# Edge-row gathering in a three-round graph kernel: the register-driven row path is dropped, the gather ring is resized, and a one-time spill area extends the directly multiplied opening steps

A Trainium2 kernel in raw Bass, reviewed for correctness before it was run.

## The reference

~~~python
import numpy as np
import jax
import jax.numpy as jnp
def _softmax(x, axis=-1):
    return jax.nn.softmax(x, axis=axis)
def _gelu(x):
    return jax.nn.gelu(x, approximate=True)
def _silu(x):
    return jax.nn.silu(x)
def _sigmoid(x):
    return jax.nn.sigmoid(x)
def _layernorm(x, axis=-1, eps=1e-05):
    m = jnp.mean(x, axis=axis, keepdims=True)
    v = jnp.var(x, axis=axis, keepdims=True)
    return (x - m) / jnp.sqrt(v + eps)
def _scatter_add(tgt, idx, src, axis=0):
    return tgt.at[idx].add(src)
def _segment_sum(src, seg, n):
    return jax.ops.segment_sum(src, seg, n)
kernel_name = 'mk_gnn_resnorm_d2_gnn_r16_6e7d3a'
def setup_inputs(seed: int=0):
    np.random.seed(seed)
    _w = jnp.asarray
    def _rec_inputs():
        import jax
        import jax.numpy as jnp
        _gk = jax.random.key(seed)
        x = -0.0006008 + 1.001 * jax.random.normal(jax.random.fold_in(_gk, 1), (6250, 256), jnp.float32)
        src = jax.random.randint(jax.random.fold_in(_gk, 2), (100000,), 0, 6250, jnp.int32)
        dst = jnp.minimum((6250 * jax.random.uniform(jax.random.fold_in(_gk, 3), (100000,)) ** 2.0).astype(jnp.int32), 99999)
        _o = jnp.argsort(dst, stable=True)
        src = src[_o]
        dst = dst[_o]
        edge_attr_64 = -9.77346e-05 + 0.999888 * jax.random.normal(jax.random.fold_in(_gk, 12), (100000, 64), jnp.float32)
        return (x, src, dst, edge_attr_64)
    x, src, dst, edge_attr_64 = _rec_inputs()
    def _L0_gnn_setup():
        import jax, jax.numpy as jnp
        import numpy as np
        N_NODES = 625
        N_EDGES = 20000
        D = 256
        key = jax.random.key(seed)
        k1, k2, k3, k4, k5 = jax.random.split(key, 5)
        x = jax.random.normal(k1, (N_NODES, D), dtype=jnp.float32)
        src = jax.random.randint(k2, (N_EDGES,), 0, N_NODES, dtype=jnp.int32)
        dst = jax.random.randint(k3, (N_EDGES,), 0, N_NODES, dtype=jnp.int32)
        s = 1.0 / np.sqrt(D)
        theta_w = jax.random.uniform(k4, (D, D), jnp.float32, -s, s)
        theta_b = jnp.zeros((D,), jnp.float32)
        phi_w = jax.random.uniform(k5, (D, D), jnp.float32, -s, s)
        phi_b = jnp.zeros((D,), jnp.float32)
        return {'x': x, 'src': src, 'dst': dst, 'theta_w': theta_w, 'theta_b': theta_b, 'phi_w': phi_w, 'phi_b': phi_b}
    _L0_gnn_all = _L0_gnn_setup()
    _L0_gnn_in = {k: v for k, v in _L0_gnn_all.items() if k in ('theta_w', 'theta_b', 'phi_w', 'phi_b')}
    del _L0_gnn_all
    def _L1_gnn_setup():
        import jax, jax.numpy as jnp
        import numpy as np
        N_NODES = 3125
        N_EDGES = 50000
        FEAT = 256
        EDIM = 64
        OUT = 256
        key = jax.random.key(seed)
        ks = jax.random.split(key, 12)
        s_in = 1.0 / np.sqrt(FEAT)
        s_u = 1.0 / np.sqrt(OUT + EDIM)
        s_ro = 1.0 / np.sqrt(OUT)
        return {'x': jax.random.normal(ks[0], (N_NODES, FEAT), jnp.float32), 'he': jax.random.normal(ks[1], (N_EDGES, EDIM), jnp.float32), 'src': jax.random.randint(ks[2], (N_EDGES,), 0, N_NODES, jnp.int32), 'dst': jax.random.randint(ks[3], (N_EDGES,), 0, N_NODES, jnp.int32), 'W_in': jax.random.normal(ks[4], (FEAT, OUT), jnp.float32) * s_in, 'b_in': jnp.zeros((OUT,), jnp.float32), 'W_u0': jax.random.normal(ks[5], (OUT + EDIM, OUT), jnp.float32) * s_u, 'b_u0': jnp.zeros((OUT,), jnp.float32), 'W_u1': jax.random.normal(ks[6], (OUT + EDIM, OUT), jnp.float32) * s_u, 'b_u1': jnp.zeros((OUT,), jnp.float32), 'W_ro': jax.random.normal(ks[7], (OUT, OUT), jnp.float32) * s_ro, 'b_ro': jnp.zeros((OUT,), jnp.float32)}
    _L1_gnn_all = _L1_gnn_setup()
    _L1_gnn_in = {k: v for k, v in _L1_gnn_all.items() if k in ('W_in', 'b_in', 'W_u0', 'b_u0', 'W_u1', 'b_u1', 'W_ro', 'b_ro')}
    del _L1_gnn_all
    return {'x': x, 'src': src, 'dst': dst, 'edge_attr_64': edge_attr_64, 'L0_gnn_theta_w': _L0_gnn_in['theta_w'], 'L0_gnn_theta_b': _L0_gnn_in['theta_b'], 'L0_gnn_phi_w': _L0_gnn_in['phi_w'], 'L0_gnn_phi_b': _L0_gnn_in['phi_b'], 'L1_gnn_W_in': _L1_gnn_in['W_in'], 'L1_gnn_b_in': _L1_gnn_in['b_in'], 'L1_gnn_W_u0': _L1_gnn_in['W_u0'], 'L1_gnn_b_u0': _L1_gnn_in['b_u0'], 'L1_gnn_W_u1': _L1_gnn_in['W_u1'], 'L1_gnn_b_u1': _L1_gnn_in['b_u1'], 'L1_gnn_W_ro': _L1_gnn_in['W_ro'], 'L1_gnn_b_ro': _L1_gnn_in['b_ro']}
def reference(x, src, dst, edge_attr_64, L0_gnn_theta_w, L0_gnn_theta_b, L0_gnn_phi_w, L0_gnn_phi_b, L1_gnn_W_in, L1_gnn_b_in, L1_gnn_W_u0, L1_gnn_b_u0, L1_gnn_W_u1, L1_gnn_b_u1, L1_gnn_W_ro, L1_gnn_b_ro):
    import jax
    import jax.numpy as jnp
    def _L0_gnn_ref(x, src, dst, theta_w, theta_b, phi_w, phi_b):
        import jax, jax.numpy as jnp
        import numpy as np
        N_NODES = 625
        N_EDGES = 20000
        D = 256
        x_src = x[src]
        x_dst = x[dst]
        theta_x = (x_dst - x_src) @ theta_w.T + theta_b
        phi_x = x_src @ phi_w.T + phi_b
        e = jax.nn.relu(theta_x + phi_x)
        out = jax.ops.segment_max(e, dst, num_segments=x.shape[0])
        return jnp.where(jnp.isfinite(out), out, 0.0)
    def _L1_gnn_ref(x, he, src, dst, W_in, b_in, W_u0, b_u0, W_u1, b_u1, W_ro, b_ro):
        import jax, jax.numpy as jnp
        import numpy as np
        N_NODES = 3125
        N_EDGES = 50000
        FEAT = 256
        EDIM = 64
        OUT = 256
        n = x.shape[0]
        hv = x @ W_in + b_in
        deg = jax.ops.segment_sum(jnp.ones_like(dst, jnp.float32), dst, num_segments=n)
        has_in = (deg > 0)[:, None]
        for W, b in ((W_u0, b_u0), (W_u1, b_u1)):
            m = jnp.concatenate([hv[src], he], axis=-1)
            m = jax.nn.relu(m @ W + b)
            msg = jax.ops.segment_max(m, dst, num_segments=n)
            hv = jnp.where(has_in, msg + hv, hv)
        return jax.nn.relu(hv @ W_ro + b_ro)
    x = _layernorm(x + _L0_gnn_ref(x, src, dst, L0_gnn_theta_w, L0_gnn_theta_b, L0_gnn_phi_w, L0_gnn_phi_b), axis=-1)
    x = _layernorm(x + _L1_gnn_ref(x, edge_attr_64, src, dst, L1_gnn_W_in, L1_gnn_b_in, L1_gnn_W_u0, L1_gnn_b_u0, L1_gnn_W_u1, L1_gnn_b_u1, L1_gnn_W_ro, L1_gnn_b_ro), axis=-1)
    return x
_drawn_inputs = setup_inputs
def setup_inputs(seed=0):
    import zlib
    import numpy as np
    out = dict(_drawn_inputs(seed))
    spreads = {'L0_gnn_theta_b': (0.0, 0.1),
     'L0_gnn_phi_b': (0.0, 0.1),
     'L1_gnn_b_in': (0.0, 0.1),
     'L1_gnn_b_u0': (0.0, 0.1),
     'L1_gnn_b_u1': (0.0, 0.338),
     'L1_gnn_b_ro': (0.0, 0.315)}
    factors = {}
    for name, (base, spread) in spreads.items():
        noise = np.random.default_rng([zlib.crc32(name.encode()), seed]).standard_normal(out[name].shape)
        drawn = base * np.exp(spread * noise) if base else spread * noise
        out[name] = jnp.asarray(drawn.astype(out[name].dtype))
    for name, factor in factors.items():
        out[name] = (out[name] * factor).astype(out[name].dtype)
    return out
~~~

## The kernel before

This version passed the check below.

Parts that the change does not touch are left out, as marked.

~~~python
import concourse.bass as bass
from concourse import mybir
from concourse.alu_op_type import AluOpType as ALU
from contextlib import ExitStack
P = 128
NODES, EDGES, D, ED = 6250, 100000, 256, 64
KH = D // P
BODY = 16
TURNS = -(-EDGES // (P * BODY))
STEPS = 2 * -(-EDGES // (2 * P))
STRIDE = TURNS * BODY
SLOTS = P * STEPS
GS = 2
GROUPS = STEPS // GS
G, H = 34, 24
SC = 8
SMALL_CHUNKS = 3
CHUNKS = -(-STEPS // SC)
NS = H // SC
HC = 8
HE_CHUNKS = -(-STEPS // HC)
NHE = 4
BANKS = 4
EDGE_BANKS = (3, 6, 6)
TILES = -(-NODES // P)
NPAD = TILES * P
NU = -(-TILES // 2)
ROUNDS = 3
EPS = 1e-5
LOWEST = -3.0e38
FAR = 1 << 20
NONE, SPARE = SLOTS, SLOTS + 1
ROW_BUFS, UNIT_BUFS = 8, 4
XT_FIRST, XT_UNITS = 4, 3
RAW = G
LATE_AT = (360, 720)
LATE = 4
LATE_ROWS = 16
CONV, NEXT0, NEXT1, OUT = range(4)
LATE_TURN = 3
WEIGHTS_AT = (LATE_TURN + 1) * BODY
FIRST_X_CHUNK = 20
assert TURNS == TILES and STRIDE % SC == 0 and H % SC == 0 and G % GS == 0 and STRIDE % HC == 0 and HC % GS == 0 and SC % GS == 0
assert STEPS % GS == 0 and BODY // 2 < STEPS - (TURNS - 1) * BODY <= BODY and GS == 2
def gnn_kernel(nc, a):
    f32, bf16, i32 = mybir.dt.float32, mybir.dt.bfloat16, mybir.dt.int32
    ACT = mybir.ActivationFunctionType
    tables = [nc.dram_tensor(f"table{r}", [NPAD, D], f32, kind="Internal").ap() for r in range(ROUNDS)]
    runs = nc.dram_tensor("runs", [SPARE + P, D], f32, kind="Internal").ap()
    runs_by_part = runs[0:SLOTS, :].rearrange("(p t) f -> p t f", p=P)
    x1T = nc.dram_tensor("x1T", [P, TILES * D], f32, kind="Internal").ap()
    msgT = nc.dram_tensor("msgT", [P, TILES * D], f32, kind="Internal").ap()
    late_src = nc.dram_tensor("late_src", [len(LATE_AT), P * LATE], i32, kind="Internal").ap()
    halves = lambda w: w.rearrange("(h k) o -> k h o", h=KH)
    flat = lambda t: t.rearrange("p k f -> p (k f)")
    ctx = ExitStack()
    with ctx:
        def sb(name, shape, dt=f32):
            return ctx.enter_context(nc.sbuf_tensor(name, shape, dt))
        def sem(name):
            return ctx.enter_context(nc.semaphore(name))
        x_sb = sb("x_sb", [P, TILES, D])
        hv_sb = sb("hv_sb", [P, TILES, D])
        gath = sb("gath", [P, G, D])
        hist = sb("hist", [P, H, D])
        he_sb = sb("he_sb", [P, NHE, HC // 2 * P])
        src_sb = sb("src_sb", [P, STEPS], i32)
        dst_f = sb("dst_f", [P, STEPS + 1])
        lift = sb("lift", [P, STEPS])
        end_row = sb("end_row", [P, TILES], i32)
        fix_from = sb("fix_from", [P, 1], i32)
        fix_to = sb("fix_to", [P, 1], i32)
        fix_rows = sb("fix_rows", [P, D])
        late_sb = sb("late_sb", [P, LATE, D])
        fix_T = sb("fix_T", [P, KH, P])
        joins_lift = sb("joins_lift", [P, P])
        w_theta = sb("w_theta", [P, KH, D])
        w_n1 = sb("w_n1", [P, KH, D])
        w_ro = sb("w_ro", [P, KH, D])
        w_in_n0 = sb("w_in_n0", [P, KH, D])
        w_in_n1 = sb("w_in_n1", [P, KH, D])
        w_in_ro = sb("w_in_ro", [P, KH, D])
        w_e = [sb(f"w_e{r}", [P, 2 * D]) for r in range(2)]
# ... lines 84 to 111 left out
        b_add, none_row = x_sb[:, 22, :], x_sb[0:1, 23, :]
        b_in_cols = x_sb[:, 24, :].rearrange("p (h k) -> p h k", h=KH)
        lastrow, lastrow_i = x_sb[:, 25, 0:P], x_sb[:, 26, 0:P].bitcast(i32)
        dst_i = flat(scratch(27, 4))[:, 0:STEPS].bitcast(i32)
        def unit(u):
            return 2 * u, min(2 * u + 2, TILES)
        def slots(ring, first, bufs, u):
            at = first + 2 * (u % bufs)
            lo, hi = unit(u)
            return ring[:, at:at + hi - lo, :]
        xT_tiles = lambda u: hv_sb[:, unit(u)[0]:unit(u)[1], :]
        xT_parts = [(u, u + 1) for u in range(XT_FIRST)]
        xT_parts += [(u, min(u + XT_UNITS, NU)) for u in range(XT_FIRST, NU, XT_UNITS)]
        raw_T = lambda n: back_T[:, n % 2 * 2:n % 2 * 2 + 2, :]
        rows = lambda u: slots(gath, 0, ROW_BUFS, u)
        outs = lambda u: slots(gath, 2 * ROW_BUFS, UNIT_BUFS, u)
        turned = lambda u: slots(hist, 0, UNIT_BUFS, u)
        staged = lambda u: slots(hist, 2 * UNIT_BUFS, UNIT_BUFS, u)
        assert 2 * (ROW_BUFS + UNIT_BUFS) <= G and 4 * UNIT_BUFS <= H
        edge_ps = ctx.enter_context(nc.psum_tensor("edge_ps", [P, max(EDGE_BANKS), 2 * D], f32))
        side_ps = ctx.enter_context(nc.psum_tensor("side_ps", [P, 2, 2 * D], f32))
        wide = lambda u: (unit(u)[1] - unit(u)[0]) * D
        product_ps = lambda u: edge_ps[:, u % BANKS, 0:wide(u)]
        turned_ps = lambda u: edge_ps[:, BANKS + u % 4, 0:wide(u)] if u % 4 < 2 else side_ps[:, u % 4 - 2, 0:wide(u)]
        query_ps = edge_ps[:, BANKS:BANKS + 2, :].rearrange("p b f -> p (b f)")
        back_ps = side_ps[:, 0, 0:D]
# ... lines 138 to 146 left out
        x_loaded = sem("x_loaded")
        none_written = sem("none_written")
        consts_made = sem("consts_made")
        setup_step = sem("setup_step")
        weights_mult = sem("weights_mult")
        xT_landed = [sem(f"xT_landed{b}") for b in range(len(xT_parts))]
        first_src = sem("first_src")
        raw_turned = sem("raw_turned")
        raw_out = sem("raw_out")
        staged_written = [sem(f"staged_written{b}") for b in range(UNIT_BUFS)]
        turned_written = [sem(f"turned_written{b}") for b in range(UNIT_BUFS)]
        out_written = [sem(f"out_written{b}") for b in range(UNIT_BUFS)]
        gathered = [sem(f"gathered{q}") for q in range(G // 2)]
        he_loaded = [sem(f"he_loaded{c}") for c in range(NHE)]
        group_summed = sem("group_summed")
        state_done = sem("state_done")
        stored = [sem(f"stored{c}") for c in range(NS)]
        query = sem("query")
        dst_rows = sem("dst_rows")
        back_loaded = [sem(f"back_loaded{b}") for b in range(4)]
        back_product = sem("back_product")
        back_kept = sem("back_kept")
        late_listed = sem("late_listed")
        late_landed = [sem(f"late_landed{n}") for n in range(ROUNDS * len(LATE_AT))]
        fix_turned = sem("fix_turned")
        fix_scanned = sem("fix_scanned")
        fix_back = sem("fix_back")
        fix_read = sem("fix_read")
        fix_joined = sem("fix_joined")
        fix_written = sem("fix_written")
        row_landed = [sem(f"row_landed{b}") for b in range(ROW_BUFS)]
        summed = sem("summed")
        aggregated = sem("aggregated")
# ... lines 180 to 186 left out
        def landed(r, u):
            here = [16 * (hi - lo) for lo, hi in map(unit, range(u % ROW_BUFS, NU, ROW_BUFS))]
            return r * sum(here) + sum(here[:u // ROW_BUFS + 1])
        def pieces(c):
            lo, hi = c * SC, min((c + 1) * SC, STEPS)
            step = GS if c >= CHUNKS - SMALL_CHUNKS else SC
            return [(t, min(t + step, hi)) for t in range(lo, hi, step)]
        def stores(n):
            return sum(len(pieces(m % CHUNKS)) for m in range(n % NS, n + 1, NS))
        def groups_to(s):
            return s // STRIDE * GROUPS + min(s % STRIDE // GS + 1, GROUPS)
        def late_group(t):
            return next((n for n, first in enumerate(LATE_AT) if first <= t < first + LATE), None)
        def by_pool(t):
            return t < STEPS and late_group(t) is None
        def pairs_in_slot(s):
            return sum(by_pool(2 * q % STRIDE) for q in range(s // 2 % (G // 2), s // 2 + 1, G // 2))
        def edge_rows(s):
            n = late_group(s % STRIDE)
            if n is not None:
                return late_sb[:, s % STRIDE - LATE_AT[n]:s % STRIDE - LATE_AT[n] + 2, :]
            return gath[:, s % G:s % G + 2, :]
        def uses(n, u):
            return n * len(range(u % UNIT_BUFS, NU, UNIT_BUFS)) + u // UNIT_BUFS
        def all_written(sems, n):
            return [(sems[b], 16 * uses(n, b)) for b in range(UNIT_BUFS)]
        conv_loads = [(w_theta[:, :, :], halves(a["theta_wT"])), (w_phi, halves(a["phi_wT"]))]
        edge_loads = [
            (src_sb[:, RAW:], a["src"][:, RAW:]), (dst_i, a["dst"]),
        ]
        edge_bits = [
# ... lines 218 to 229 left out
        CLEARS = 3
        setup_at = {}
        BACKS = ROUNDS * TILES
        def first_feed(n):
            return max(0, n - TILES) if n <= 2 * TILES else 2 * n - 3 * TILES
        def feeds(n):
            return range(first_feed(n), first_feed(n + 1))
        def fed_tile(f):
            return TILES + f if f < TILES else (3 * TILES + f) // 2
        def back_tiles(r, i):
            if r == 0 and i < 2 * (LATE_TURN + 2):
                return range(max(0, 2 * (i - LATE_TURN - 2)), max(0, 2 * (i - LATE_TURN - 1)))
            return range(i, i + 1)
        block = ctx.enter_context(nc.Block())
        @block.vector
        def _(dve):
            V = nc.vector
            after = V.drain
            def reached(name, ins):
                ins.then_inc(setup_step, 1)
                setup_at[name] = len(setup_at) + 1
            V.memset(next_i[:, :], FAR).then_inc(cleared, 1)
            V.memset(w_e[0][:, :], 0.0).then_inc(cleared, 1)
            V.memset(w_e[1][:, :], 0.0).then_inc(cleared, 1)
            reached("none row", V.memset(none_row, LOWEST))
            dve.wait_ge(conv_loaded, 16 * len(conv_loads))
            reached("conv weights", V.tensor_tensor(w_diff, w_phi, w_theta[:, :, :], ALU.subtract))
            V.memset(hist[:, H - 1, :], 0.0)
# ... lines 258 to 261 left out
            for n in range(3):
                V.tensor_scalar(row_is[:, n:n + 1], part_no[:, :], float(n), None, ALU.is_equal)
            dve.wait_ge(edges_loaded, 16 * len(edge_loads))
            dve.wait_ge(bits_loaded, 16 * len(edge_bits))
            V.tensor_copy(dst_f[:, 0:STEPS], dst_i)
            V.tensor_scalar(dst_f[:, STEPS:], part_no[:, :], float(STEPS), None, ALU.mult)
# ... lines 268 to 282 left out
            def pick_rows(along):
# ... lines 284 to 286 left out
                V.scalar_tensor_tensor(onehot[:, :], along, bounds[:, 1:2], above, ALU.is_lt,
                                       ALU.mult).then_inc(query, 1)
            def find_ends(q, nodes, at, by):
                dve.wait_ge(dst_rows, q + 1)
                V.tensor_scalar(junk[:, :], query_ps[:, 0:STEPS], nodes, 0.0, ALU.is_le, ALU.add,
# ... lines 292 to 301 left out
                V.tensor_scalar(bounds[:, :], bounds[:, :], by, None, ALU.subtract)
                V.tensor_scalar(node_no[:, :], node_no[:, :], by, None, ALU.add).then_inc(query, 1)
            pick_rows(lastrow)
            find_ends(0, dst_f[:, STEPS - 1:STEPS], at_end[:, 0:1], 0.0)
# ... lines 306 to 314 left out
            def bias_columns():
                dve.wait_ge(w_loaded, 16 * len(weight_loads))
                for h in range(KH):
                    last = V.tensor_copy(b_in_cols[:, h, :], b_in_col[:, h:h + 1].to_broadcast([P, P]))
# ... lines 319 to 342 left out
            def edge_maxima(r):
                for t in range(STEPS):
                    s = r * STRIDE + t
                    if s == 0:
                        for written, n in all_written(staged_written, 1):
                            dve.wait_ge(written, n)
                    if r == 0 and t == WEIGHTS_AT:
                        weights_and_biases()
                    if r == 0 and t % BODY == 0:
                        pick_rows(col_no[:, :])
                    if s % SC == 0 and s >= H:
                        dve.wait_ge(stored[s // SC % NS], 16 * stores(s // SC - NS))
                    if s % GS == 0:
                        dve.wait_ge(group_summed, groups_to(s))
                    V.drain()
                    edges = edge_bank(r, t)[:, t % 2 * D:(t % 2 + 1) * D]
                    state = V.scalar_tensor_tensor(hist[:, s % H, :], hist[:, (s - 1) % H, :], lift[:, t:t + 1], edges,
                                                   ALU.add, ALU.max)
                    if s % GS == GS - 1:
                        state.then_inc(state_done, 1)
                    if r == 0 and t % BODY == BODY // 2 - 1:
                        i = t // BODY
                        find_ends(i + 1, node_no[:, 0:1], end_row[:, i:i + 1], float(P))
                        if i == LATE_TURN:
                            bias_columns()
            def join_runs(r):
                dve.wait_ge(fix_turned, r + 1)
                for h in range(KH):
                    V.tensor_tensor_scan(fix_T[:, h, :], joins_lift[:, :], join_ps[0][:, h * P:(h + 1) * P], 0.0,
                                         ALU.add, ALU.max).then_inc(fix_scanned, 1)
                dve.wait_ge(fix_back, r + 1)
                dve.wait_ge(fix_read, 16 * (r + 1))
                V.tensor_tensor(fix_rows[:, :], join_ps[1], fix_rows[:, :], ALU.max).then_inc(fix_joined, 1)
            def norm_units(n, to_sum, add):
                for u in range(NU + 1):
# ... lines 378 to 406 left out
            def stage_with_base(u):
                lo, hi = unit(u)
                dve.wait_ge(product, 2 * NU + u + 1)
                if uses(2, u):
                    dve.wait_ge(staged_written[u % UNIT_BUFS], 16 * uses(2, u))
                V.tensor_tensor(flat(staged(u)), product_ps(u), flat(hv_sb[:, lo:hi, :]), ALU.add).then_inc(product_out, 1)
            def add_base(u, y):
# ... lines 414 to 433 left out
        def _(sp):
            sp.dma_start(src_sb[:, 0:RAW], a["src"][:, 0:RAW]).then_inc(first_src, 16)
            for to, of in conv_loads:
                sp.dma_start(to, of).then_inc(conv_loaded, 16)
            for to, of in edge_loads:
                sp.dma_start(to, of).then_inc(edges_loaded, 16)
            def write_table(r, u):
                lo, hi = unit(u)
                sp.wait_ge(product_out, r * NU + u + 1)
                sp.dma_start(tables[r][lo * P:hi * P, :].rearrange("(k p) f -> p k f", p=P),
                             staged(u)).then_inc(staged_written[u % UNIT_BUFS], 16)
            def write_turned(r, u):
                lo, hi = unit(u)
                sp.wait_ge(turned_out, r * NU + u + 1)
                sp.dma_start((x1T, msgT)[r][:, lo * D:hi * D], flat(turned(u))).then_inc(turned_written[u % UNIT_BUFS], 16)
            late_regs = [nc.sync.alloc_register(f"late_reg{k}") for k in range(LATE_ROWS)]
            def late_rows(r, c):
                for n, first in enumerate(LATE_AT):
                    batches = P * LATE // LATE_ROWS
                    i = c - (first // SC - 2 - batches)
                    if not 0 <= i < batches:
                        continue
                    if i == 0 and n == 0:
                        sp.wait_ge(late_listed, 16 * len(LATE_AT))
                        for written, m in all_written(staged_written, r + 1):
                            sp.wait_ge(written, m)
                    if i == 0 and r + n > 0:
                        before = (r, n - 1) if n > 0 else (r - 1, len(LATE_AT) - 1)
                        sp.wait_ge(group_summed, groups_to(before[0] * STRIDE + LATE_AT[before[1]] + LATE - 1))
                    nc.sync.load(late_regs, late_src[n:n + 1, i * LATE_ROWS:(i + 1) * LATE_ROWS])
                    for k, reg in enumerate(late_regs):
                        p, t = divmod(i * LATE_ROWS + k, LATE)
                        row = nc.sync.snap(reg, min_val=0, max_val=NPAD - 1)
                        sp.dma_start(late_sb[p:p + 1, t, :], tables[r][bass.DynSlice(row, 1), :]
                                     ).then_inc(late_landed[r * len(LATE_AT) + n], 16)
            def store_runs(r):
                for c in range(CHUNKS):
                    late_rows(r, c)
                    if r == 0 and 0 <= c - FIRST_X_CHUNK < TILES:
                        i = c - FIRST_X_CHUNK
                        if i == 0:
                            sp.wait_ge(setup_step, setup_at["all"])
                            sp.wait_ge(none_written, 16)
                        sp.dma_start(x_sb[:, i, :], a["x"][i * P:(i + 1) * P, :]).then_inc(x_loaded, 16)
                    n = r * CHUNKS + c
                    for t, end in pieces(c):
                        s = r * STRIDE + t
                        sp.wait_ge(state_done, groups_to(r * STRIDE + end - 1))
                        sp.dma_start(runs_by_part[:, t:end, :], hist[:, s % H:s % H + end - t, :]
                                     ).then_inc(stored[n % NS], 16)
            def write_out(u):
                lo, hi = unit(u)
                sp.wait_ge(normed, NU + u + 1)
                if hi < TILES:
                    sp.dma_start(a["out"][lo * P:hi * P, :].rearrange("(k p) f -> p k f", p=P),
                                 outs(u)).then_inc(out_written[u % UNIT_BUFS], 16)
                else:
                    left = NODES - lo * P
                    sp.dma_start(a["out"][lo * P:NODES, :], outs(u)[0:left, 0, :]).then_inc(out_written[u % UNIT_BUFS], 16)
            for n, first in enumerate(LATE_AT):
                with nc.allow_non_contiguous_dma("small layouts"):
                    sp.dma_start(late_src[n:n + 1, :].rearrange("o (p k) -> (o p) k", k=LATE), a["src"][:, first:first + LATE]
                                 ).then_inc(late_listed, 16)
            for u in range(NU):
                write_table(0, u)
            sp.wait_ge(setup_step, setup_at["none row"])
            sp.dma_start(runs[NONE:NONE + 1, :], none_row).then_inc(none_written, 16)
            store_runs(0)
            for u in range(NU + 1):
                if u < NU:
                    write_turned(0, u)
                if u > 0:
# ... lines 506 to 515 left out
            for written, n in all_written(out_written, 1):
                sp.wait_ge(written, n)
        @block.gpsimd
        def _(pool):
            nc.gpsimd.iota(col_no[:, :], [[1, P]], base=0, channel_multiplier=0,
                           allow_small_or_imprecise_dtypes=True).then_inc(consts_made, 1)
            nc.gpsimd.iota(part_no[:, :], [[0, 1]], base=0, channel_multiplier=1,
                           allow_small_or_imprecise_dtypes=True).then_inc(consts_made, 1)
            pool.wait_ge(cleared, 1)
            for to, of in edge_bits:
                with nc.allow_non_contiguous_dma("small layouts"):
                    pool.dma_start(to, of).then_inc(bits_loaded, 16)
            def gather_edges(r):
                for t in filter(by_pool, range(STEPS)):
                    s = r * STRIDE + t
                    if s % GS == 0 and s >= G:
                        pool.wait_ge(group_summed, groups_to(s - G))
                    if s == RAW:
                        pool.wait_ge(edges_loaded, 16 * len(edge_loads))
                        for written, n in all_written(staged_written, 1):
                            pool.wait_ge(written, n)
                    pool.indirect_dma_start(gath[:, s % G, :], None, a["x"] if s < RAW else tables[r],
                                            bass.IndirectOffsetOnAxis(src_sb[:, t:t + 1], 0)
                                            ).then_inc(gathered[s % G // 2], 16)
            def join_partitions(r):
                for n in range((r + 1) * CHUNKS - NS, (r + 1) * CHUNKS):
                    pool.wait_ge(stored[n % NS], 16 * stores(n))
                if r == 0:
                    pool.wait_ge(setup_step, setup_at["rows to fix"])
                pool.indirect_dma_start(fix_rows[:, :], None, runs[0:SLOTS, :],
                                        bass.IndirectOffsetOnAxis(fix_from[:, 0:1], 0)).then_inc(fix_read, 16)
                pool.wait_ge(fix_joined, r + 1)
                pool.indirect_dma_start(runs, bass.IndirectOffsetOnAxis(fix_to[:, 0:1], 0), fix_rows[:, :],
                                        None).then_inc(fix_written, 16)
            def gather_maxima(r):
                pool.wait_ge(fix_written, 16 * (r + 1))
                if r == 0:
                    pool.wait_ge(none_written, 16)
                    pool.wait_ge(query, 2 * (TILES + 1))
                for u in range(NU):
                    lo, hi = unit(u)
                    if u >= ROW_BUFS and r == 0:
                        pool.wait_ge(normed, u - ROW_BUFS + 1)
                    elif u >= ROW_BUFS:
                        pool.wait_ge(tile_turned, r * NU + u - ROW_BUFS + 1)
                    for k in range(hi - lo):
                        pool.indirect_dma_start(rows(u)[:, k, :], None, runs[0:SPARE, :],
                                                bass.IndirectOffsetOnAxis(end_row[:, lo + k:lo + k + 1], 0)
                                                ).then_inc(row_landed[u % ROW_BUFS], 16)
            for r in range(ROUNDS):
                if r == 0:
                    pool.wait_ge(first_src, 16)
                else:
                    for written, n in all_written(staged_written, r + 1):
                        pool.wait_ge(written, n)
                    for written, n in all_written(turned_written, r):
                        pool.wait_ge(written, n)
                gather_edges(r)
                join_partitions(r)
                gather_maxima(r)
        @block.scalar
        def _(act):
            A = nc.scalar
            def stage(r, u):
                act.wait_ge(product, r * NU + u + 1)
                if uses(r, u):
                    act.wait_ge(staged_written[u % UNIT_BUFS], 16 * uses(r, u))
                A.copy(flat(staged(u)), product_ps(u)).then_inc(product_out, 1)
            def load_he(r, c):
                n = (r - 1) * HE_CHUNKS + c
                if n >= NHE:
                    act.wait_ge(group_summed, groups_to(STRIDE + (n - NHE + 1) * HC - 1))
                lo, hi = c * HC // 2 * P, min((c + 1) * HC, STEPS) // 2 * P
                act.dma_start(he_sb[:, n % NHE, 0:hi - lo], a["he"][:, lo:hi]).then_inc(he_loaded[n % NHE], 16)
# ... lines 590 to 625 left out
            def deviations(n, u):
                lo, hi = unit(u)
                at = u % UNIT_BUFS
                act.wait_ge(aggregated, n * NU + u + 1)
                A.activation(std[:, at, :], mv[:, at, :, 1], ACT.Sqrt, bias=eps_col[:, 0:1]).then_inc(std_ready, 1)
            def normalise(n, u, to, of):
                lo, hi = unit(u)
# ... lines 633 to 643 left out
            for n in range(RAW // 2):
                act.wait_ge(raw_turned, n + 1)
                if n >= 2:
                    act.wait_ge(group_summed, n - 1)
                A.copy(flat(raw_T(n)), raw_ps(n)).then_inc(raw_out, 1)
            act.wait_ge(cleared, CLEARS)
# ... lines 650 to 663 left out
            for written, n in all_written(staged_written, 2):
                act.wait_ge(written, n)
            first_he(1)
            for written, n in all_written(turned_written, 1):
                act.wait_ge(written, n)
            feed_edges(1)
            for u in range(NU):
# ... lines 671 to 673 left out
            for written, n in all_written(turned_written, 2):
                act.wait_ge(written, n)
            feed_edges(2)
            for u in range(NU + 3):
# ... lines 678 to 687 left out
        def _(pe):
            T = nc.tensor
            def linear(to, lefts, rights, bias=None):
                terms = [(left[:, h * P:(h + 1) * P], right[:, h, :]) for left, right in zip(lefts, rights) for h in range(KH)]
                for m, (left, right) in enumerate(terms):
# ... lines 693 to 696 left out
            def pick(q):
                pe.wait_ge(query, 2 * q + 1)
                for lo, hi in ((0, 2 * D), (2 * D, STEPS + 1)):
                    last = T.matmul(query_ps[:, lo:hi], onehot[:, :], dst_f[:, lo:hi], start=True, stop=True)
                last.then_inc(dst_rows, 1)
            def multiply(r, u, left, right, bias=None):
                if r == ROUNDS and u >= BANKS:
                    pe.wait_ge(summed, u - BANKS + 1)
                elif r * NU + u >= BANKS:
                    pe.wait_ge(product_out, r * NU + u - BANKS + 1)
                lo, hi = unit(u)
                for k in range(hi - lo):
                    last = linear(product_ps(u)[:, k * D:(k + 1) * D], [left[:, k, :]], [right], bias)
                last.then_inc(product, 1)
            def back(n):
                r = n // TILES
                if n == 0:
                    pe.wait_ge(setup_step, setup_at["all"])
                for f in feeds(n):
                    pe.wait_ge(back_loaded[f % 4], 16 * (f // 4 + 1))
                if n > 0:
                    pe.wait_ge(back_kept, n)
                lefts = [back_T[:, f % 4, :] for f in feeds(n)] if r > 0 else [hv_sb[:, n, :]]
                linear(back_ps, lefts, ((w_theta,), (w_in_n1,), (w_in_ro, w_ro))[r],
                       (CONV, NEXT1, OUT)[r]).then_inc(back_product, 1)
            def multiply_weights():
                pe.wait_ge(setup_step, setup_at["b_in columns"])
                rights = (w_n0, w_n1, w_ro)
                for n, w in enumerate(rights):
                    for m in range(KH):
                        for h in range(KH):
                            T.matmul(weights_ps[n][:, m * D:(m + 1) * D], w_inT[:, h, m * P:(m + 1) * P], w[:, h, :],
                                     start=(h == 0), stop=(h == KH - 1))
                for w, to in zip(rights, (edge_ps[:, 3, 0:D], edge_ps[:, 3, D:], side_ps[:, 1, 0:D])):
                    for h in range(KH):
                        last = T.matmul(to, b_in_cols[:, h, :], w[:, h, :], start=(h == 0), stop=(h == KH - 1))
                last.then_inc(weights_mult, 1)
            def turn_raw(n):
                pe.wait_ge(gathered[n], 2 * 16)
                if n >= 2:
                    pe.wait_ge(raw_out, n - 1)
                for k in range(2):
                    for h in range(KH):
                        last = T.transpose(raw_ps(n)[:, k * D + h * P:k * D + (h + 1) * P],
                                           gath[:, 2 * n + k, h * P:(h + 1) * P], ident[:, :])
                last.then_inc(raw_turned, 1)
            def multiply_raw(n):
                if n + 1 < RAW // 2:
                    turn_raw(n + 1)
                pe.wait_ge(raw_out, n + 1)
                for k in range(2):
                    last = linear(edge_bank(0, 2 * n)[:, k * D:(k + 1) * D], [raw_T(n)[:, k, :]], [w_diff])
                return last
            def wait_rows(s):
                r, t = divmod(s, STRIDE)
                n = late_group(t)
                if n is None:
                    pe.wait_ge(gathered[s % G // 2], 2 * 16 * pairs_in_slot(s))
                elif t == LATE_AT[n]:
                    pe.wait_ge(late_landed[r * len(LATE_AT) + n], 16 * P * LATE)
            def first_rows():
                turn_raw(0)
                for g in range(GROUPS):
                    turn_no, at = g // (BODY // GS), g % (BODY // GS) * GS
                    if g == 0:
                        pe.wait_ge(product_out, NU)
                    if g * GS >= 2 * EDGE_BANKS[0]:
                        pe.wait_ge(state_done, g - 2 * EDGE_BANKS[0] // GS + 1)
                    for t in range(g * GS, (g + 1) * GS, 2):
                        if t < RAW:
                            last = multiply_raw(t // 2)
                        else:
                            wait_rows(t)
                            last = T.matmul(edge_bank(0, t), ident[:, :], flat(edge_rows(t)), start=True, stop=True)
                    last.then_inc(group_summed, 1)
                    if at == GS:
                        pick(turn_no + 1)
                    if at == BODY // 4:
                        for t in back_tiles(0, turn_no):
                            back(t)
                    if turn_no == LATE_TURN and at == BODY // 2 + GS:
                        multiply_weights()
            def messages(r):
                for g in range(GROUPS):
                    c = (r - 1) * HE_CHUNKS + g * GS // HC
                    if g * GS % HC == 0:
                        pe.wait_ge(he_loaded[c % NHE], 16 * (c // NHE + 1))
                    if g * GS >= 2 * EDGE_BANKS[r]:
                        pe.wait_ge(state_done, r * GROUPS + g - 2 * EDGE_BANKS[r] // GS + 1)
                    for t in range(g * GS, (g + 1) * GS, 2):
                        s = r * STRIDE + t
                        bank = edge_bank(r, t)
                        at = s % HC // 2 * P
                        T.matmul(bank, he_sb[:, c % NHE, at:at + P], w_e[r - 1][:, :], start=True, stop=False)
                        wait_rows(s)
                        last = T.matmul(bank, ident[:, :], flat(edge_rows(s)), start=False, stop=True)
                    last.then_inc(group_summed, 1)
                    if g % (BODY // GS) == BODY // GS // 4:
                        back(r * TILES + g // (BODY // GS))
            def turn(r, u, of):
                if r * NU + u >= 4:
                    pe.wait_ge(turned_out, r * NU + u - 3)
                lo, hi = unit(u)
                for k in range(hi - lo):
# ... lines 801 to 803 left out
                last.then_inc(tile_turned, 1)
            pe.wait_ge(setup_step, setup_at["conv weights"])
            for u in range(NU):
                for n, (first, end) in enumerate(xT_parts):
                    if u == first:
                        pe.wait_ge(xT_landed[n], 16)
                multiply(0, u, xT_tiles(u), w_diff)
            pick(0)
            for r in range(ROUNDS):
                if r == 0:
                    first_rows()
                else:
                    pe.wait_ge(product_out, (r + 1) * NU)
                    messages(r)
                pe.wait_ge(state_done, (r + 1) * GROUPS)
                if r == 0:
                    pe.wait_ge(query, 2 * (TILES + 1))
                at = (r * STRIDE + STEPS - 1) % H
                for h in range(KH):
                    last = T.transpose(join_ps[0][:, h * P:(h + 1) * P], hist[:, at, h * P:(h + 1) * P], ident[:, :])
                last.then_inc(fix_turned, 1)
                pe.wait_ge(fix_scanned, KH * (r + 1))
                for h in range(KH):
                    last = T.transpose(join_ps[1][:, h * P:(h + 1) * P], fix_T[:, h, :], ident[:, :])
                last.then_inc(fix_back, 1)
                pe.wait_ge(fix_joined, r + 1)
                pe.wait_ge(back_kept, (r + 1) * TILES)
                for u in range(NU + 1):
                    if u < NU and r == 0:
                        lo, hi = unit(u)
                        pe.wait_ge(normed, u + 1)
                        turn(0, u, x_sb[:, lo:hi, :])
                    elif u < NU:
                        pe.wait_ge(row_landed[u % ROW_BUFS], landed(r, u))
                        turn(r, u, rows(u))
                    if u > 0:
                        pe.wait_ge(turned_out, r * NU + u)
                        multiply(r + 1, u - 1, turned(u - 1), (w_in_n0, w_n1, w_ro)[r], NEXT0 if r == 0 else None)
def kernel(x, src, dst, edge_attr_64, L0_gnn_theta_w, L0_gnn_theta_b, L0_gnn_phi_w, L0_gnn_phi_b, L1_gnn_W_in,
# ... lines 843 to 867 left out
    for name, v in arrays.items():
        v = np.ascontiguousarray(v)
        given[f"in_{name}"] = v
        aps[name] = nc.dram_tensor(f"in_{name}", v.shape, mybir.dt.from_np(v.dtype), kind="ExternalInput").ap()
    aps["out"] = nc.dram_tensor("out_nodes", [NODES, D], mybir.dt.float32, kind="ExternalOutput").ap()
# ... lines 873 to 875 left out
~~~

## The change

The change gives every edge-row gather to the pool queue and removes the path in which SP loaded row numbers into registers and fetched rows one at a time. The SBUF this frees enlarges the gather ring from 34 to 38 slots. Twelve further opening steps are gathered from the raw features into tiles of `x_sb` that are not yet needed, so 50 steps can start before the first table is written. Ring positions, semaphore counts and waits are remapped so that the spilled steps use no ring slot.

~~~diff
--- before.py
+++ after.py
@@ -11,9 +11,9 @@
 STRIDE = TURNS * BODY
 SLOTS = P * STEPS
 GS = 2
 GROUPS = STEPS // GS
-G, H = 34, 24
+G, H = 38, 24
 SC = 8
 SMALL_CHUNKS = 3
 CHUNKS = -(-STEPS // SC)
 NS = H // SC
@@ -31,16 +31,15 @@
 FAR = 1 << 20
 NONE, SPARE = SLOTS, SLOTS + 1
 ROW_BUFS, UNIT_BUFS = 8, 4
 XT_FIRST, XT_UNITS = 4, 3
-RAW = G
-LATE_AT = (360, 720)
-LATE = 4
-LATE_ROWS = 16
+SPILL, SPILL_TILE = 12, 32
+RAW = G + SPILL
 CONV, NEXT0, NEXT1, OUT = range(4)
-LATE_TURN = 3
-WEIGHTS_AT = (LATE_TURN + 1) * BODY
+EARLY_TURNS = 3
+WEIGHTS_AT = (EARLY_TURNS + 1) * BODY
 FIRST_X_CHUNK = 20
+assert SPILL % GS == 0 and SPILL_TILE + SPILL <= TILES
 assert TURNS == TILES and STRIDE % SC == 0 and H % SC == 0 and G % GS == 0 and STRIDE % HC == 0 and HC % GS == 0 and SC % GS == 0
 assert STEPS % GS == 0 and BODY // 2 < STEPS - (TURNS - 1) * BODY <= BODY and GS == 2
 def gnn_kernel(nc, a):
     f32, bf16, i32 = mybir.dt.float32, mybir.dt.bfloat16, mybir.dt.int32
@@ -49,9 +48,8 @@
     runs = nc.dram_tensor("runs", [SPARE + P, D], f32, kind="Internal").ap()
     runs_by_part = runs[0:SLOTS, :].rearrange("(p t) f -> p t f", p=P)
     x1T = nc.dram_tensor("x1T", [P, TILES * D], f32, kind="Internal").ap()
     msgT = nc.dram_tensor("msgT", [P, TILES * D], f32, kind="Internal").ap()
-    late_src = nc.dram_tensor("late_src", [len(LATE_AT), P * LATE], i32, kind="Internal").ap()
     halves = lambda w: w.rearrange("(h k) o -> k h o", h=KH)
     flat = lambda t: t.rearrange("p k f -> p (k f)")
     ctx = ExitStack()
     with ctx:
@@ -70,9 +68,8 @@
         end_row = sb("end_row", [P, TILES], i32)
         fix_from = sb("fix_from", [P, 1], i32)
         fix_to = sb("fix_to", [P, 1], i32)
         fix_rows = sb("fix_rows", [P, D])
-        late_sb = sb("late_sb", [P, LATE, D])
         fix_T = sb("fix_T", [P, KH, P])
         joins_lift = sb("joins_lift", [P, P])
         w_theta = sb("w_theta", [P, KH, D])
         w_n1 = sb("w_n1", [P, KH, D])
@@ -121,8 +118,9 @@
             return ring[:, at:at + hi - lo, :]
         xT_tiles = lambda u: hv_sb[:, unit(u)[0]:unit(u)[1], :]
         xT_parts = [(u, u + 1) for u in range(XT_FIRST)]
         xT_parts += [(u, min(u + XT_UNITS, NU)) for u in range(XT_FIRST, NU, XT_UNITS)]
+        spill = x_sb[:, SPILL_TILE:SPILL_TILE + SPILL, :]
         raw_T = lambda n: back_T[:, n % 2 * 2:n % 2 * 2 + 2, :]
         rows = lambda u: slots(gath, 0, ROW_BUFS, u)
         outs = lambda u: slots(gath, 2 * ROW_BUFS, UNIT_BUFS, u)
         turned = lambda u: slots(hist, 0, UNIT_BUFS, u)
@@ -152,8 +150,9 @@
         xT_landed = [sem(f"xT_landed{b}") for b in range(len(xT_parts))]
         first_src = sem("first_src")
         raw_turned = sem("raw_turned")
         raw_out = sem("raw_out")
+        spilled = [sem(f"spilled{q}") for q in range(SPILL // 2)]
         staged_written = [sem(f"staged_written{b}") for b in range(UNIT_BUFS)]
         turned_written = [sem(f"turned_written{b}") for b in range(UNIT_BUFS)]
         out_written = [sem(f"out_written{b}") for b in range(UNIT_BUFS)]
         gathered = [sem(f"gathered{q}") for q in range(G // 2)]
@@ -165,10 +164,8 @@
         dst_rows = sem("dst_rows")
         back_loaded = [sem(f"back_loaded{b}") for b in range(4)]
         back_product = sem("back_product")
         back_kept = sem("back_kept")
-        late_listed = sem("late_listed")
-        late_landed = [sem(f"late_landed{n}") for n in range(ROUNDS * len(LATE_AT))]
         fix_turned = sem("fix_turned")
         fix_scanned = sem("fix_scanned")
         fix_back = sem("fix_back")
         fix_read = sem("fix_read")
@@ -194,19 +191,25 @@
         def stores(n):
             return sum(len(pieces(m % CHUNKS)) for m in range(n % NS, n + 1, NS))
         def groups_to(s):
             return s // STRIDE * GROUPS + min(s % STRIDE // GS + 1, GROUPS)
-        def late_group(t):
-            return next((n for n, first in enumerate(LATE_AT) if first <= t < first + LATE), None)
-        def by_pool(t):
-            return t < STEPS and late_group(t) is None
+        def real(t):
+            return t < STEPS
+        def in_spill(s):
+            return G <= s < RAW
+        def ring_place(s):
+            return s if s < G else s - SPILL
         def pairs_in_slot(s):
-            return sum(by_pool(2 * q % STRIDE) for q in range(s // 2 % (G // 2), s // 2 + 1, G // 2))
+            at = ring_place(s) // 2
+            steps = [2 * q if 2 * q < G else 2 * q + SPILL for q in range(at % (G // 2), at + 1, G // 2)]
+            return sum(real(step % STRIDE) for step in steps)
+        def slot_filled(s):
+            return gathered[ring_place(s) % G // 2]
         def edge_rows(s):
-            n = late_group(s % STRIDE)
-            if n is not None:
-                return late_sb[:, s % STRIDE - LATE_AT[n]:s % STRIDE - LATE_AT[n] + 2, :]
-            return gath[:, s % G:s % G + 2, :]
+            if in_spill(s):
+                return spill[:, s - G:s - G + 2, :]
+            at = ring_place(s) % G
+            return gath[:, at:at + 2, :]
         def uses(n, u):
             return n * len(range(u % UNIT_BUFS, NU, UNIT_BUFS)) + u // UNIT_BUFS
         def all_written(sems, n):
             return [(sems[b], 16 * uses(n, b)) for b in range(UNIT_BUFS)]
@@ -236,10 +239,10 @@
             return range(first_feed(n), first_feed(n + 1))
         def fed_tile(f):
             return TILES + f if f < TILES else (3 * TILES + f) // 2
         def back_tiles(r, i):
-            if r == 0 and i < 2 * (LATE_TURN + 2):
-                return range(max(0, 2 * (i - LATE_TURN - 2)), max(0, 2 * (i - LATE_TURN - 1)))
+            if r == 0 and i < 2 * (EARLY_TURNS + 2):
+                return range(max(0, 2 * (i - EARLY_TURNS - 2)), max(0, 2 * (i - EARLY_TURNS - 1)))
             return range(i, i + 1)
         block = ctx.enter_context(nc.Block())
         @block.vector
         def _(dve):
@@ -362,9 +365,9 @@
                         state.then_inc(state_done, 1)
                     if r == 0 and t % BODY == BODY // 2 - 1:
                         i = t // BODY
                         find_ends(i + 1, node_no[:, 0:1], end_row[:, i:i + 1], float(P))
-                        if i == LATE_TURN:
+                        if i == EARLY_TURNS:
                             bias_columns()
             def join_runs(r):
                 dve.wait_ge(fix_turned, r + 1)
                 for h in range(KH):
@@ -445,31 +448,10 @@
             def write_turned(r, u):
                 lo, hi = unit(u)
                 sp.wait_ge(turned_out, r * NU + u + 1)
                 sp.dma_start((x1T, msgT)[r][:, lo * D:hi * D], flat(turned(u))).then_inc(turned_written[u % UNIT_BUFS], 16)
-            late_regs = [nc.sync.alloc_register(f"late_reg{k}") for k in range(LATE_ROWS)]
-            def late_rows(r, c):
-                for n, first in enumerate(LATE_AT):
-                    batches = P * LATE // LATE_ROWS
-                    i = c - (first // SC - 2 - batches)
-                    if not 0 <= i < batches:
-                        continue
-                    if i == 0 and n == 0:
-                        sp.wait_ge(late_listed, 16 * len(LATE_AT))
-                        for written, m in all_written(staged_written, r + 1):
-                            sp.wait_ge(written, m)
-                    if i == 0 and r + n > 0:
-                        before = (r, n - 1) if n > 0 else (r - 1, len(LATE_AT) - 1)
-                        sp.wait_ge(group_summed, groups_to(before[0] * STRIDE + LATE_AT[before[1]] + LATE - 1))
-                    nc.sync.load(late_regs, late_src[n:n + 1, i * LATE_ROWS:(i + 1) * LATE_ROWS])
-                    for k, reg in enumerate(late_regs):
-                        p, t = divmod(i * LATE_ROWS + k, LATE)
-                        row = nc.sync.snap(reg, min_val=0, max_val=NPAD - 1)
-                        sp.dma_start(late_sb[p:p + 1, t, :], tables[r][bass.DynSlice(row, 1), :]
-                                     ).then_inc(late_landed[r * len(LATE_AT) + n], 16)
             def store_runs(r):
                 for c in range(CHUNKS):
-                    late_rows(r, c)
                     if r == 0 and 0 <= c - FIRST_X_CHUNK < TILES:
                         i = c - FIRST_X_CHUNK
                         if i == 0:
                             sp.wait_ge(setup_step, setup_at["all"])
@@ -489,12 +471,8 @@
                                  outs(u)).then_inc(out_written[u % UNIT_BUFS], 16)
                 else:
                     left = NODES - lo * P
                     sp.dma_start(a["out"][lo * P:NODES, :], outs(u)[0:left, 0, :]).then_inc(out_written[u % UNIT_BUFS], 16)
-            for n, first in enumerate(LATE_AT):
-                with nc.allow_non_contiguous_dma("small layouts"):
-                    sp.dma_start(late_src[n:n + 1, :].rearrange("o (p k) -> (o p) k", k=LATE), a["src"][:, first:first + LATE]
-                                 ).then_inc(late_listed, 16)
             for u in range(NU):
                 write_table(0, u)
             sp.wait_ge(setup_step, setup_at["none row"])
             sp.dma_start(runs[NONE:NONE + 1, :], none_row).then_inc(none_written, 16)
@@ -525,19 +503,25 @@
             for to, of in edge_bits:
                 with nc.allow_non_contiguous_dma("small layouts"):
                     pool.dma_start(to, of).then_inc(bits_loaded, 16)
             def gather_edges(r):
-                for t in filter(by_pool, range(STEPS)):
+                for t in range(STEPS):
                     s = r * STRIDE + t
-                    if s % GS == 0 and s >= G:
-                        pool.wait_ge(group_summed, groups_to(s - G))
+                    if s % GS == 0 and s >= RAW:
+                        before = ring_place(s) - G
+                        pool.wait_ge(group_summed, groups_to(before if before < G else before + SPILL))
                     if s == RAW:
                         pool.wait_ge(edges_loaded, 16 * len(edge_loads))
                         for written, n in all_written(staged_written, 1):
                             pool.wait_ge(written, n)
-                    pool.indirect_dma_start(gath[:, s % G, :], None, a["x"] if s < RAW else tables[r],
-                                            bass.IndirectOffsetOnAxis(src_sb[:, t:t + 1], 0)
-                                            ).then_inc(gathered[s % G // 2], 16)
+                    if in_spill(s):
+                        pool.indirect_dma_start(spill[:, s - G, :], None, a["x"],
+                                                bass.IndirectOffsetOnAxis(src_sb[:, t:t + 1], 0)
+                                                ).then_inc(spilled[(s - G) // 2], 16)
+                    else:
+                        pool.indirect_dma_start(gath[:, ring_place(s) % G, :], None, a["x"] if s < RAW else tables[r],
+                                                bass.IndirectOffsetOnAxis(src_sb[:, t:t + 1], 0)
+                                                ).then_inc(slot_filled(s), 16)
             def join_partitions(r):
                 for n in range((r + 1) * CHUNKS - NS, (r + 1) * CHUNKS):
                     pool.wait_ge(stored[n % NS], 16 * stores(n))
                 if r == 0:
@@ -731,15 +715,18 @@
                     for h in range(KH):
                         last = T.matmul(to, b_in_cols[:, h, :], w[:, h, :], start=(h == 0), stop=(h == KH - 1))
                 last.then_inc(weights_mult, 1)
             def turn_raw(n):
-                pe.wait_ge(gathered[n], 2 * 16)
+                if in_spill(2 * n):
+                    pe.wait_ge(spilled[n - G // 2], 2 * 16)
+                else:
+                    pe.wait_ge(gathered[n], 2 * 16)
                 if n >= 2:
                     pe.wait_ge(raw_out, n - 1)
                 for k in range(2):
                     for h in range(KH):
                         last = T.transpose(raw_ps(n)[:, k * D + h * P:k * D + (h + 1) * P],
-                                           gath[:, 2 * n + k, h * P:(h + 1) * P], ident[:, :])
+                                           edge_rows(2 * n)[:, k, h * P:(h + 1) * P], ident[:, :])
                 last.then_inc(raw_turned, 1)
             def multiply_raw(n):
                 if n + 1 < RAW // 2:
                     turn_raw(n + 1)
@@ -747,14 +734,9 @@
                 for k in range(2):
                     last = linear(edge_bank(0, 2 * n)[:, k * D:(k + 1) * D], [raw_T(n)[:, k, :]], [w_diff])
                 return last
             def wait_rows(s):
-                r, t = divmod(s, STRIDE)
-                n = late_group(t)
-                if n is None:
-                    pe.wait_ge(gathered[s % G // 2], 2 * 16 * pairs_in_slot(s))
-                elif t == LATE_AT[n]:
-                    pe.wait_ge(late_landed[r * len(LATE_AT) + n], 16 * P * LATE)
+                pe.wait_ge(slot_filled(s), 2 * 16 * pairs_in_slot(s))
             def first_rows():
                 turn_raw(0)
                 for g in range(GROUPS):
                     turn_no, at = g // (BODY // GS), g % (BODY // GS) * GS
@@ -773,9 +755,9 @@
                         pick(turn_no + 1)
                     if at == BODY // 4:
                         for t in back_tiles(0, turn_no):
                             back(t)
-                    if turn_no == LATE_TURN and at == BODY // 2 + GS:
+                    if turn_no == EARLY_TURNS and at == BODY // 2 + GS:
                         multiply_weights()
             def messages(r):
                 for g in range(GROUPS):
                     c = (r - 1) * HE_CHUNKS + g * GS // HC
~~~

## The check

The check is the build for the chip, then a run in the instruction-level simulator with its race detector on. The run must end, and the outputs must be finite and agree with the reference within bounds. The ways it can end:

A. it passes
B. a data race: two accesses to the same memory (SBUF, PSUM or DRAM) that nothing orders, a PSUM bank conflict among them
C. a semaphore race: a wait that different increments can meet, or an increment or clear that is not ordered with a wait and can change what the wait sees
D. deadlock or hang: instructions wait on each other for ever, whether the build finds the cycle, the simulator stops, or the run times out
E. NaN or inf turns up in an output or on the way
F. wrong values: finite, but they differ from the reference by more than the check allows
G. a read of memory that was never written or still holds another tile's data, or an access out of bounds
H. the build refuses the kernel: no space, an operand or instruction that the hardware rules do not allow, or a check of the builder such as low-precision accumulation
I. the chip stops the program with an error

## The review, before the run

Constants: STEPS = 782, STRIDE = 784, GROUPS = 391, TILES = 49, G = 38, RAW = 50.

**Spill area, the riskiest new sharing.** `spill` is `x_sb` tiles 32..43.
- The visible early tenants of `x_sb` end with `scratch(27, 4)`, tiles 27..30. Earlier scratch definitions are not shown; the visible numbering ascends, so an overlap looks unlikely.
- The pool writes each pair once, and `turn_raw` waits `spilled[n - G // 2]` for 2*16, for n = 19..24. That covers both DMAs of a pair.
- SP overwrites these tiles with x at chunks 52..63. Before chunk 52 it has waited `state_done` for chunk 51, which is 208 groups.
- Every spill transpose is behind `raw_turned`, `raw_out`, then `group_summed` of at most 25, which DVE waits for before `state_done`. The reuse is ordered.

**Ring mapping.** Steps 0..37 take places 0..37, and step 50 onward takes place s-12.
- Parity is kept and G is even, so `gath[:, at:at + 2, :]` never wraps.
- Step 50 reuses slot 0 and waits `groups_to(0)` = 1. Step 87 has `before` = 37. Step 88 has `before` = 38, mapped back to step 50. All match the slot's previous tenant.
- `in_spill` takes the global s, so rounds 1 and 2 never enter the spill.

**Counts on `gathered`.** `pairs_in_slot` lists the places of the slot, maps each to its step and drops the absent pair 782/783 of each round.
- The pool adds 32 per real pair, and PE waits 32 times the count.
- For step 820, `before` is the missing step 782. `groups_to` clamps to 391, which is later than the true previous tenant, 744.
- The next increment on a slot therefore always follows PE's wait for the previous one, so no wait is ambiguous.

**Longer raw phase.** Raw groups are now 0..24.
- ACT's loop uses `RAW // 2` and waits `group_summed` n-1 before it reuses `raw_T`. PE waits `raw_out` n-1 before it reuses `raw_ps`.
- `multiply_weights` runs at g = 29, after PE has passed `raw_out` 25, so any bank it shares with `raw_ps` is drained.
- The first `back` in round 0 comes in turn 5. `back_T` has no feed until round 1, so `raw_T` still owns it.

**Deadlock.** The pool issues steps 38..49 with no wait. At step 50, besides the slot's own wait for count 1, whose gathers it has long issued, it waits only for loads and table writes, which precede `first_rows` and need no gather.
- DVE waits `w_loaded` at t = 55, in group 27. If ACT issues those loads after the raw loop, that loop needs PE only through g = 23. PE's `state_done` bound is g-2, so there is no cycle.
- `pick(3)` at g = 17 needs DVE only at t = 32.

**Removed SP waits.** `late_rows` waited on `staged_written`. The pool waits for the same writes before the gathers from each table, and DVE guards `hist` at s == 0 and later follows through `group_summed`. Nothing visible leaned on SP's copy of the wait.

**Space and indices.** `gath` grows by 4096 bytes per partition and `late_sb` frees 4096. Semaphores rise by one net, and the visible code uses roughly a hundred, under the 256 on the core that the Trainium skill's overview page gives, of which some are reserved. `src_sb[:, 0:RAW]` covers t < 50 under `first_src`, and `src_sb[:, RAW:]` is waited for at s == RAW. `edge_rows(2 * n)[:, k, ...]` slices a view as other code does.

**Numerics.** A raw step computes x times `w_diff`, the same product that the table holds, so sixteen more such steps change only rounding.

Least trusted: the unseen scratch definitions in `x_sb`, and the unseen ACT lines after the raw loop.

Chances: A 0.88, B 0.04, C 0.01, D 0.02, E 0.01, F 0.02, G 0.01, H 0.01, I 0.00.

Forecast: A

## The result

The version passed the check. It also gave the right result on a Trainium2 chip.

## Why

The version passed the simulator check and also gave the right result on a Trainium2 chip. What follows is why the risky places hold. The slips named were not run.

**Spill tiles.** `spill` lends tiles 32 to 43 of `x_sb` to steps 38 to 49. The pool fills each pair once, and PE waits for both gathers with `pe.wait_ge(spilled[n - G // 2], 2 * 16)`.

The later owner is SP's load into `x_sb[:, i, :]`, which reaches tile 32 at chunk 52. By then SP has passed `sp.wait_ge(state_done, groups_to(r * STRIDE + end - 1))` for chunk 51. That is `groups_to(415)` = 208, while the last spilled group is number 24 and is done at a count of 25. DVE counts a group in `state_done` only after its `group_summed`, so every spill read precedes the overwrite.

The tile choice matters. With `SPILL_TILE` at 20 the area would have lain over `b_add`, `none_row`, the `b_in` columns and the scratch at tiles 22 to 30. The new assert would not have caught that.

**Ring reuse.** `ring_place` takes the twelve spilled steps out of the count, so the step that held a slot before must be mapped back: `groups_to(before if before < G else before + SPILL)`.
- Step 50 has `before` 0 and waits for count 1.
- Step 86 has `before` 36 and waits for count 19. Step 87, the odd one of the pair, has no wait of its own and follows it in the pool's order.
- Step 88 has `before` 38, mapped to step 50, and waits for count 26.

Without `+ SPILL`, step 88 would wait for count 20 and could overwrite slot 0 while step 50, summed in group 25, was still unread.

**Counts on `gathered`.** `pairs_in_slot` maps each place back to a step before it asks `real(step % STRIDE)`. This finds the absent pair 782/783 at place 770, in slot 10. Step 820 sits at place 808 in the same slot. There are 22 places up to it, one of them empty, so PE waits for 21 * 32 = 672, which is what the pool has issued.

Without the mapping, place 770 would have counted as real and PE would have waited for 704. In code order the pool's next increment on slot 10 is step 858, behind a wait for count 410, the group of step 820. PE would hold that group back while waiting for the increment, so each would wait for the other. Before that, step 794 at place 782 would have counted as absent, and PE would have waited for 640 instead of 672 and not for that pair's own gathers.

Step 820's own reuse wait maps to the absent step 782. `groups_to` clamps it to 391, later than the true previous tenant, step 744.

**The longer raw phase.** There are now 25 raw groups. ACT writes `raw_T(n)` after `act.wait_ge(group_summed, n - 1)`, so group n-2 has read that half of `back_T`. PE writes `raw_ps(n)` after `pe.wait_ge(raw_out, n - 1)`. Both waits are counted by `n` alone, and the loop bound, the `first_src` load and the switch from `a["x"]` to `tables[r]` follow `RAW`.

**What was removed.** SP's waits on `staged_written` in `late_rows` stood before its own row reads from the table, and no printed line leans on them for anything else. The pool keeps the same waits at `s == RAW` and at the start of later rounds. SBUF use is level: the ring grows by 4096 bytes per partition and `late_sb` gave back 4096. Semaphores rise by one.

**Not settled.** The printed code does not show every early tenant of `x_sb`. That none conflicts with the spill in tiles 32 to 43 rests on the passing run, not on a line. Nothing shown measures whether the change is faster.

## On a chip

The code does not fix when a gather lands, and the Trainium skill's page on DMA warns that when two DMAs in flight share one semaphore, a count below their full total does not show that either has landed. Here the code waits for the full 32 per pair and lets the next pair onto a slot's semaphore only after `group_summed`, so that hazard is closed. The chip result agrees, though one right result does not cover every timing.

## The review in hindsight

The forecast was right. The deciding step was the ring arithmetic: "Step 88 has `before` = 38, mapped back to step 50", together with the case of step 820, where the missing pair at the round boundary meets the shifted places. Those are the two points where a remapped ring most easily goes wrong, and both were worked with numbers.

The spill lifetime was also closed by a count, 208 groups against at most 25, instead of by the remark that the tiles are used later.

The review rightly kept its doubt for the early tenants of `x_sb`. No printed line closes that point, and the run did. One thing could have been sharper: it stated that PE waits "32 times the count" without giving a total. For slot 10 at step 820 that total is 672, and it shows at once that the absent pair is not counted.

## What to carry to other kernels

When some steps of a stream leave a ring, check both directions of the new mapping: step to place for the address, and place back to step for the reuse wait and the semaphore count. Work the first reuse, the first reuse of a shifted step, and any absent step at a round boundary with real numbers. When a buffer is lent before its main use, find the first write of the later owner and compare the count it has already waited for with the count of the last borrowed read.
